# A change to a kernel

A Trainium2 kernel in raw Bass for eight cores. Each change is traced through the code before it is run; then its result is given, and at the end why.

## The inputs

From the reference program:

~~~python
kernel_name = 'mk_cond_seq_d4_seqx_r4_31fcd0'
~~~

The reference program's inputs, by name, type and shape, before any split over the cores:

~~~text
x: float32 [16, 256, 256]
cond_2048: float32 [16, 512]
mask_BxSx1_fk1: float32 [16, 256, 1]
mask_BxS_ff1: float32 [16, 256]
mask_BxS_ik0: int32 [16, 256]
L0_cond_ln_w: float32 [256]
L0_cond_ln_b: float32 [256]
L0_cond_Wq: float32 [256, 256]
L0_cond_bq: float32 [256]
L0_cond_Wk: float32 [256, 256]
L0_cond_bk: float32 [256]
L0_cond_Wv: float32 [256, 256]
L0_cond_bv: float32 [256]
L0_cond_W_emb: float32 [512, 512]
L0_cond_b_emb: float32 [512]
L0_cond_ln2_w: float32 [256]
L0_cond_ln2_b: float32 [256]
L0_cond_W_out: float32 [256, 256]
L0_cond_b_out: float32 [256]
L1_cond_norm_w: float32 [256]
L1_cond_norm_b: float32 [256]
L1_cond_q_w: float32 [256, 256]
L1_cond_q_b: float32 [256]
L1_cond_k_w: float32 [256, 256]
L1_cond_k_b: float32 [256]
L1_cond_v_w: float32 [256, 256]
L1_cond_v_b: float32 [256]
L1_cond_emb_w: float32 [512, 512]
L1_cond_emb_b: float32 [512]
L1_cond_sb_norm_w: float32 [256]
L1_cond_sb_norm_b: float32 [256]
L1_cond_out_w: float32 [256, 256]
L1_cond_out_b: float32 [256]
L2_cond_norm_scale: float32 [256]
L2_cond_norm_bias: float32 [256]
L2_cond_Wq: float32 [256, 256]
L2_cond_bq: float32 [256]
L2_cond_Wk: float32 [256, 256]
L2_cond_bk: float32 [256]
L2_cond_Wv: float32 [256, 256]
L2_cond_bv: float32 [256]
L2_cond_film_emb_W: float32 [512, 512]
L2_cond_film_emb_b: float32 [512]
L2_cond_film_norm_scale: float32 [256]
L2_cond_film_norm_bias: float32 [256]
L2_cond_film_out_W: float32 [256, 256]
L2_cond_film_out_b: float32 [256]
L3_cond_ln_g: float32 [256]
L3_cond_ln_b: float32 [256]
L3_cond_ada_w: float32 [768, 512]
L3_cond_ada_b: float32 [768]
L3_cond_in_proj_w: float32 [1024, 256]
L3_cond_conv_w: float32 [512, 4]
L3_cond_conv_b: float32 [512]
L3_cond_x_proj_w: float32 [96, 512]
L3_cond_dt_proj_w: float32 [512, 64]
L3_cond_dt_proj_b: float32 [512]
L3_cond_A_log: float32 [512, 16]
L3_cond_D_param: float32 [512]
L3_cond_out_proj_w: float32 [256, 512]
~~~

## The kernel

This version passes the check below. Parts that the changes do not touch are left out, as marked.

~~~python
from contextlib import ExitStack
import numpy as np
import concourse.bass as bass
from concourse import mybir
F32 = mybir.dt.float32
BF16 = mybir.dt.bfloat16
I32 = mybir.dt.int32
ALU = mybir.AluOpType
ACT = mybir.ActivationFunctionType
AX = mybir.AxisListType
P = 128
CORES = 8
B, T, D = 2, 256, 256
E = 512
TT = T // P
FT = D // P
KE = E // P
BT = B * T
EPS = 1e-5
LANES = range(B)
LINEAR_STEP = {0: 0, 2: 1}
HEADS = (8, 16, 16)
DI, N, RANK, TAPS = 2 * D, 16, 64, 4
MT = DI // P
# ... lines 25 to 27 left out
BLOCKS = BT // P
SH = HEADS[1]
DH = D // SH
# ... lines 31 to 45 left out
VECTORS = tuple((f"{n}{l}", FT) for l in range(3) for n in ("ln_w", "ln_b")) \
# ... lines 47 to 49 left out
    + (("conv", MT * TAPS), ("conv_b", MT), ("dt_b", MT), ("d", MT), ("a_log", MT * N),
       ("keep0", B * TT), ("keep1", B * TT))
VECTOR_COLUMNS = sum(w for _, w in VECTORS)
ROWS = {0: ("bq", "bv", "b_out"), 1: ("bv", "b_out"), 2: ("bq", "bv", "b_out")}
class Signal:
    def __init__(self, sem, per=1):
        self.sem, self.per = sem, per
    def nth(self, step, n):
        return step * self.per + n
class Turn(Signal):
    def __init__(self, sem, lane):
        super().__init__(sem, B)
# ... lines 62 to 64 left out
def wait(eng, signal, step, n=1):
    eng.wait_ge(signal.sem, signal.nth(step, n))
# ... lines 67 to 74 left out
def shaped(view, shape):
    names = "abcdef"[:len(shape)]
    sizes = dict(zip(names, shape))
    return view.rearrange(f"p ({' '.join(names)}) -> p {' '.join(names)}", **sizes)
class Cutter:
    def __init__(self, keep):
        self.keep, self.at = keep, {}
    def cut(self, store, shape, partitions=P):
# ... lines 83 to 86 left out
def stay_warm(pe, spare, ident, n):
    for _ in range(n):
        pe.matmul(spare[:, 0:P], ident[:], ident[:], start=True, stop=True)
class Persistent:
    def __init__(self, nc, ctx):
        def sb(name, shape, dt=F32):
            return ctx.enter_context(nc.sbuf_tensor(name, shape, dt))
        self.x = sb("x_rows", [P, B * TT, D])
        self.ident = sb("ident", [P, P])
        self.vectors = sb("vectors", [P, VECTOR_COLUMNS])
        self.col = columns_of(self.vectors)
        self.mod_scale = [sb(f"mod_scale{l}", [P, FT, B]) for l in range(4)]
        self.mod_shift = [sb(f"mod_shift{l}", [P, FT, B]) for l in range(4)]
        self.in_w = sb("in_w", [P, FT, 2 * DI])
        self.x_w = sb("x_w", [P, MT, XR])
        self.dt_w = sb("dt_w", [RANK, DI])
        self.gate = sb("gate", [P, B, D])
        self.out_w = sb("out_w", [P, MT, D])
        self.gated_out_w = sb("gated_out_w", [P, B, MT, D])
# ... lines 106 to 108 left out
        self.eps = sb("eps", [P, TT])
# ... lines 110 to 113 left out
        self.psum = ctx.enter_context(nc.psum_tensor("psum", [P, 8 * BT], F32))
        self.mamba_w_in = ctx.enter_context(nc.semaphore("mamba_w_in"))
        self.stored = ctx.enter_context(nc.semaphore("stored"))
def attention_layers(nc, ctx, a, keep):
# ... lines 118 to 122 left out
    def lanes_cut(store, *shape):
        return [cutter.cut(store, shape) for _ in LANES]
    def lanes(name, shape, dt=F32):
        return [sb(f"{name}_{p}", shape, dt) for p in LANES]
    def sem(name):
        return ctx.enter_context(nc.semaphore(name))
    def signals(name, per=1):
        return [Signal(sem(f"{name}_{p}"), per) for p in LANES]
    def turns(name):
        both = sem(f"{name}_by_lane")
        return [Turn(both, p) for p in LANES]
    x, ident, col = keep.x, keep.ident, keep.col
# ... lines 135 to 138 left out
    row = [{n: row_store[l][:, i, :] for i, n in enumerate(ROWS[l])} for l in range(3)]
    key_mask = [sb("key_mask0", [P, B, T]), None, sb("key_mask2", [P, B, T], I32)]
    keep2_raw = sb("keep2_raw", [P, B * TT], I32)
    keep2 = sb("keep2", [P, B * TT])
    keep_row = [col["keep0"], col["keep1"], keep2[:]]
    block_mask = [sb("block_mask0", [P, P]), None, sb("block_mask2", [P, P])]
    cond = sb("cond", [P, KE, B])
    cond_wide = sb("cond_wide", [P, KE, HEAD_ROWS])
    pick = sb("pick", [P, B])
    pick_wide = sb("pick_wide", [P, B, P])
    emb_rows = [sb(f"emb_rows{l}", [P, (3 if l == 3 else 2) * D]) for l in range(4)]
    emb = [sb(f"emb{l}", [P, 2 * FT, B]) for l in range(4)]
    gain = [sb(f"gain{l}", [P, FT, B]) for l in range(4)]
# ... lines 152 to 157 left out
    feats = lanes_cut("feats", FT, T)
    mask_bias = lanes("mask_bias", [P, T])
    k_feats = lanes_cut("linear", FT, T)
# ... lines 161 to 166 left out
    q_feats = lanes_cut("heads", FT, T)
# ... lines 168 to 171 left out
    mask_pad = lanes("mask_pad", [P, T])
    k_pad = lanes_cut("scores", GROUPS_OF_HEADS, T)
    q_pad = lanes_cut("scores", GROUPS_OF_HEADS, T)
# ... lines 175 to 179 left out
    probs = [t[:, at:at + HG * T].rearrange("p (h s t) -> p h s t", h=HG // 2, s=TT)
             for t, at in ((flat[0], HG * T), (flat[1], HG * T), (flat[2], 0), (flat[2], HG * T))]
    y_heads = [flat[p][:, 0:HG * T].rearrange("p (g t) -> p g t", t=T) for p in LANES]
# ... lines 183 to 185 left out
    def upper(bank):
        return bank[:, 512:1024]
    emb_bank = [upper(bank) for bank in (bank_b[1], bank_a[0], bank_b[1], bank_a[0])]
    emb_ps = [upper(bank)[:, 0:2 * FT * B].rearrange("p (m b) -> p m b", b=B)
              for bank in (bank_b[1], bank_b[1], bank_a[0], bank_b[1])]
    gate_bank = upper(bank_a[1])
    gate_ps = upper(bank_b[0]).rearrange("p (b d) -> p b d", b=B)
    key_slot, query_slot = [bank_a[0], bank_b[0]], [bank_b[0], bank_b[0]]
    def block_in(slot, m):
        return (upper(slot) if m else slot)[:, 0:T]
# ... lines 196 to 200 left out
    def by_feat(bank):
        return bank[:, 0:FT * T].rearrange("p (f t) -> p f t", f=FT)
    def by_row(bank):
        return bank[:, 0:TT * D].rearrange("p (t f) -> p t f", t=TT)
    def by_group(bank):
        return bank[:].rearrange("p (g t) -> p g t", g=GROUPS_OF_HEADS)
    def by_pair(bank):
        return bank[:].rearrange("p (h s t) -> p h s t", h=HG // 2, s=TT)
# ... lines 209 to 227 left out
        sem(n) for n in ("cond_ready", "emb_rowed", "emb_copied", "emb_done", "mod_step"))
    pad_made, key_prepared = turns("pad_made"), signals("key_prepared")
    gate_done, gate_ready, rate_step = (sem(n) for n in ("gate_done", "gate_ready", "rate_step"))
    N_FILLS = 3 * B
# ... lines 232 to 255 left out
    def turn_rows(pe, target, source, done):
# ... lines 257 to 259 left out
        last.then_inc(done.sem, 1)
    def project_rows(pe, target, source, weight, done):
# ... lines 262 to 265 left out
        last.then_inc(done.sem, 1)
    def project_feats(pe, bank, source, weight, done):
        for m in range(FT):
            for k in range(FT):
                last = pe.matmul(by_feat(bank)[:, m, :], weight[:, k, m * P:(m + 1) * P], source[:, k, :],
                                 start=(k == 0), stop=(k == FT - 1))
        last.then_inc(done.sem, 1)
# ... lines 273 to 359 left out
    def project_blocks(pe, p, target, n, done, blocks):
        for m in blocks:
# ... lines 362 to 364 left out
            last.then_inc(done[p].sem, 1)
    def head_rows(tile, j, g):
        return tile[j * HEAD_ROWS:(j + 1) * HEAD_ROWS, g, :]
    def scores(pe, slots, left, right, g, done):
# ... lines 369 to 373 left out
        last.then_inc(done.sem, 1)
# ... lines 375 to 473 left out
    def scalar_begin(act, l):
        for p in LANES:
            wait(act, x_turned[p], l)
            for f in range(FT):
                last = act.activation(feats[p][:, f, :], by_feat(bank_a[p])[:, f, :], ACT.Identity,
                                      bias=col[f"ln_b{l}"][:, f:f + 1], scale=col[f"ln_w{l}"][:, f:f + 1])
            last.then_inc(feats_ready[p].sem, 1)
    def scalar_end(act, l):
        act.wait_ge(mod_step, MOD_STEPS * (l + 1))
        for p in LANES:
            wait(act, h_turned[p], l)
            for f in range(FT):
                last = act.activation(feats[p][:, f, :], h_turn[l][p][:, f, :], ACT.Silu,
                                      bias=keep.mod_shift[l][:, f, p:p + 1], scale=keep.mod_scale[l][:, f, p:p + 1])
            last.then_inc(h_ready[p].sem, 1)
    def scalar_linear(act, l):
        i = LINEAR_STEP[l]
        act.activation(warm[:], keep.eps[:], ACT.Exp)
        for p in LANES:
            wait(act, k_masked[p], i)
            for f in range(FT):
                last = act.activation(k_feats[p][:, f, :], k_feats[p][:, f, :], ACT.Exp, bias=k_negmax[p][:, f:f + 1],
# ... lines 496 to 498 left out
        act.activation(q_rows[0][:], q_rows[0][:], ACT.Exp).then_inc(q_exp[0].sem, 1)
        if l == 2:
            scale_values(act, 0, l, v_rows[0], by_row(upper(bank_a[0])))
        for p in LANES:
            wait(act, k_turned[p], i)
            act.activation(k_rows[p][:], by_row(bank_b[p]), ACT.Copy).then_inc(k_ready[p].sem, 1)
        wait(act, q_shifted[1], i)
        act.activation(q_rows[1][:], q_rows[1][:], ACT.Exp).then_inc(q_exp[1].sem, 1)
        for p in LANES:
            wait(act, q_turned[p], i)
            act.activation(q_feats[p][:], by_feat(upper(bank_b[p])), ACT.Copy).then_inc(q_ready[p].sem, 1)
        if l == 0:
            act.activation(keep.decay_rate[:], col["a_log"], ACT.Exp).then_inc(rate_step, 1)
        act.activation(warm[:], keep.eps[:], ACT.Silu)
        if l == 0:
            copy_rows(act, 0)
    def scale_values(act, p, l, rows_out, source):
        wait(act, v_done[p], l)
        for t in range(TT):
            last = act.activation(rows_out[:, t], source[:, t], ACT.Copy, scale=keep_row[l][:, p * TT + t:p * TT + t + 1])
        last.then_inc(v_scaled[p].sem, 1)
    def copy_rows(act, l):
        act.wait_ge(emb_rowed, l + 1)
        last = act.activation(emb_rows[l][:, 0:2 * D], emb_bank[l], ACT.Copy)
        if l == 3:
            last = act.activation(emb_rows[l][:, 2 * D:3 * D], gate_bank[:, 0:D], ACT.Copy)
        last.then_inc(emb_copied, 1)
    def prepare_keys(act, p):
        wait(act, pad_made[p], 0)
        for g in range(GROUPS_OF_HEADS):
            act.activation(k_pad[p][:, g, :], mask_pad[p][:], ACT.Identity, bias=col["bk1"][:, g:g + 1],
                           scale=col["other_rows"][:, g % 2:g % 2 + 1]).then_inc(key_prepared[p].sem, 1)
    def scalar_softmax(act):
        for p in LANES:
            for g in range(GROUPS_OF_HEADS):
                wait(act, query_done[p], 0, g // 2 + 1)
                act.activation(q_pad[p][:, g, :], block_in(query_slot[p], g // 2), ACT.Identity, bias=col["bq1"][:, g:g + 1],
                               scale=col["data_rows"][:, g % 2:g % 2 + 1]).then_inc(query_ready[p].sem, 1)
            if p == 0:
                prepare_keys(act, 1)
        act.activation(warm[:], keep.eps[:], ACT.Exp)
        for p in LANES:
            scale_values(act, p, 1, v_heads[p][:, :, :, 0:DH], heads_of(by_row(value_slot[p])))
        for p in LANES:
            for u in range(PAIRS_OF_HEADS):
# ... lines 544 to 549 left out
                act.activation(probs[n % len(probs)], by_pair(score_ring[n % len(score_ring)]), ACT.Exp)\
                   .then_inc(exp_ready[p].sem, 1)
        wait(act, pv_done[1], 0, GROUPS_OF_HEADS)
        act.activation(y_heads[1][:, 2:4, :], by_group(head_slot)[:, 2:4, :], ACT.Copy).then_inc(yh_ready[1].sem, 1)
        act.activation(warm[:], keep.eps[:], ACT.Silu)
    def modulate(dve, l):
# ... lines 556 to 558 left out
        dve.tensor_tensor(emb[l][:], emb_ps[l], col[f"emb_b{l}"].unsqueeze(2).broadcast_to([P, 2 * FT, B]), ALU.add)\
           .then_inc(mod_step, 1)
        dve.wait_ge(mod_step, n + 1)
        dve.tensor_scalar(gain[l][:], emb[l][:, scale, :], 1.0, None, ALU.add).then_inc(mod_step, 1)
        dve.wait_ge(mod_step, n + 2)
        dve.tensor_tensor(keep.mod_scale[l][:], gain[l][:], col[f"mod_w{l}"].unsqueeze(2).broadcast_to([P, FT, B]),
                          ALU.mult).then_inc(mod_step, 1)
        dve.tensor_tensor(gain[l][:], gain[l][:], col[f"mod_b{l}"].unsqueeze(2).broadcast_to([P, FT, B]), ALU.mult)\
           .then_inc(mod_step, 1)
        dve.wait_ge(mod_step, n + 4)
        dve.tensor_tensor(keep.mod_shift[l][:], gain[l][:], emb[l][:, shift, :], ALU.add).then_inc(mod_step, 1)
    def row_stats(dve, p, source, done):
# ... lines 571 to 575 left out
        last.then_inc(done.sem, 1)
    def row_norm(dve, p, l, source, rstd_done, done):
        wait(dve, rstd_done, l)
        for t in range(TT):
            last = dve.tensor_scalar(rows[p][:, t, :], source[:, t, :], mean_var[p][:, t, 0:1], rstd[p][:, t:t + 1],
                                     ALU.subtract, ALU.mult)
        last.then_inc(done.sem, 1)
    def gpsimd_bias(pool, l):
        for p in LANES:
# ... lines 585 to 590 left out
            pool.tensor_tensor(v_bias[p][:], row[l]["bv"].unsqueeze(1).broadcast_to([P, TT, D]),
                               keep_row[l][:, p * TT:(p + 1) * TT].unsqueeze(2).broadcast_to([P, TT, D]), ALU.mult)\
                .then_inc(bias_kept[p].sem, 1)
    def gpsimd_values(pool, p, l, scaled, bias):
        wait(pool, v_scaled[p], l - 1)
        wait(pool, bias_kept[p], l)
        pool.tensor_tensor(scaled, scaled, bias, ALU.add).then_inc(v_ready[p].sem, 1)
# ... lines 598 to 603 left out
    def row_rstd(pool, p, l, stats_done, done, nth):
        wait(pool, stats_done, l)
        pool.tensor_tensor(rstd[p][:], mean_var[p][:, :, 1], keep.eps[:], ALU.add).then_inc(eps_added[p], 1)
        pool.wait_ge(eps_added[p], nth)
        pool.tensor_tensor(rstd[p][:], rstd[p][:], keep.minus_half[:], ALU.pow).then_inc(done.sem, 1)
# ... lines 609 to 611 left out
    def add_bias(dve, l):
        for p in LANES:
            dve.tensor_tensor(x_lane(p), x_lane(p), row[l]["b_out"].unsqueeze(1).broadcast_to([P, TT, D]), ALU.add)\
               .then_inc(bias_added[p].sem, 1)
    def add_x(dve, l, p):
        wait(dve, out_done[p], l)
        wait(dve, bias_added[p], l)
        dve.tensor_tensor(x_lane(p), h_out[l][p], x_lane(p), ALU.add).then_inc(x_ready[p].sem, 1)
# ... lines 620 to 626 left out
    def vector_end(dve, l):
# ... lines 628 to 644 left out
        if l == 0:
            dve.wait_ge(rate_step, 1)
            dve.tensor_scalar(keep.decay_rate[:], keep.decay_rate[:], -1.0, None, ALU.mult).then_inc(rate_step, 1)
        if l == 2:
# ... lines 649 to 651 left out
            dve.tensor_tensor(keep.gate[:], gate_ps, gate_b[:].unsqueeze(1).broadcast_to([P, B, D]), ALU.add)\
# ... lines 653 to 660 left out
    def vector_linear(dve, l):
# ... lines 662 to 669 left out
        for p in LANES:
            if l == 0:
                dve.tensor_scalar(mask_bias[p][:], key_mask[l][:, p, :], 1.0, 1e6, ALU.subtract, ALU.mult)\
                   .then_inc(mask_made[p].sem, 1)
            else:
                dve.tensor_scalar(mask_bias[p][:], key_mask[l][:, p, :], 1.0, -1e30, ALU.is_equal, ALU.mult)\
                   .then_inc(mask_made[p].sem, 1)
        for p in LANES:
            wait(dve, k_done[p], i)
            wait(dve, mask_made[p], i)
            for f in range(FT):
                last = dve.scalar_tensor_tensor(k_feats[p][:, f, :], by_feat(bank_b[p])[:, f, :],
                                                col[f"bk{l}"][:, f:f + 1], mask_bias[p][:], ALU.add, ALU.add)
# ... lines 683 to 685 left out
        for p in LANES:
            wait(dve, q_done[p], i)
            dve.tensor_tensor(q_rows[p][:], by_row(bank_a[p]), row[l]["bq"].unsqueeze(1).broadcast_to([P, TT, D]),
                              ALU.add).then_inc(q_read[p].sem, 1)
# ... lines 690 to 693 left out
            dve.tensor_tensor(by_head(q_rows[p][:], heads), by_head(q_rows[p][:], heads),
                              q_max[p][:, 0:n_q].unsqueeze(2).broadcast_to([P, n_q, dh]), ALU.subtract)\
               .then_inc(q_shifted[p].sem, 1)
            if p == 0:
                for lane in LANES:
                    wait(dve, k_exp[lane], i)
                    dve.reciprocal(k_sum[lane][:], k_sum[lane][:]).then_inc(k_inverted[lane].sem, 1)
                    if v_first:
                        wait(dve, k_inverted[lane], i)
                        for f in range(FT):
                            last = dve.tensor_scalar(k_feats[lane][:, f, :], k_feats[lane][:, f, :],
                                                     k_sum[lane][:, f:f + 1], None, ALU.mult)
                        last.then_inc(k_normed[lane].sem, 1)
        for p in (LANES if l == 0 else (1,)):
# ... lines 708 to 711 left out
            for t in range(TT):
                last = dve.scalar_tensor_tensor(v_rows[p][:, t, :], by_row(upper(bank_a[p]))[:, t, :],
                                                keep_row[l][:, p * TT + t:p * TT + t + 1], v_bias[p][:, t, :],
                                                ALU.mult, ALU.add)
            last.then_inc(v_ready[p].sem, 1)
        for p in LANES:
# ... lines 718 to 720 left out
            if v_first:
                last = dve.tensor_tensor(att[p][:], got, block_mask[l][:].unsqueeze(1).broadcast_to([P, FT, P]),
                                         ALU.mult)
            else:
                for f in range(FT):
                    last = dve.scalar_tensor_tensor(att[p][:, f, :], got[:, f, :], k_sum[p][:, f:f + 1],
                                                    block_mask[l][:], ALU.mult, ALU.mult)
            last.then_inc(att_ready[p].sem, 1)
        for p in LANES:
            wait(dve, q_exp[p], i)
            dve.tensor_reduce(q_rsum[p][:, 0:n_q], by_head(q_rows[p][:], heads), AX.X, ALU.add)\
# ... lines 732 to 734 left out
        for p in LANES:
            wait(dve, y_done[p], i)
            wait(dve, q_inverted[p], i)
            dve.tensor_tensor(by_head(y[p][:], heads), by_head(by_row(bank_b[p]), heads),
                              q_rsum[p][:, 0:n_q].unsqueeze(2).broadcast_to([P, n_q, dh]), ALU.mult)\
               .then_inc(y_ready[p].sem, 1)
    def pad_key_mask(dve):
        dve.wait_ge(mask_in[1], 16 * B)
        for p in LANES:
            dve.tensor_scalar(mask_pad[p][:], mask_pad[p][:], 1.0, 1e6, ALU.subtract, ALU.mult).then_inc(pad_made[p].sem, 1)
    def vector_softmax(dve):
        l = 1
        def keys(p):
            for g in range(GROUPS_OF_HEADS):
                wait(dve, key_done[p], 0, g // 2 + 1)
                wait(dve, key_prepared[p], 0, g + 1)
                dve.scalar_tensor_tensor(k_pad[p][:, g, :], block_in(key_slot[p], g // 2), col["data_rows"][:, g % 2:g % 2 + 1],
                                         k_pad[p][:, g, :], ALU.mult, ALU.add).then_inc(key_ready[p].sem, 1)
# ... lines 753 to 758 left out
        def shift_query(p):
            wait(dve, max_turned[p], 0)
            dve.tensor_tensor(q_pad[p][:], by_group(max_slot[p]), q_pad[p][:], ALU.add).then_inc(query_shifted[p].sem, 1)
# ... lines 762 to 778 left out
    def divide_heads(dve, p, half):
# ... lines 780 to 786 left out
        ins = dve.tensor_tensor(y[p][:, :, half * P:(half + 1) * P].rearrange("p t (h e) -> p t h e", e=DH),
                                got[:, :, 0:DH].rearrange("p (t h) e -> p t h e", t=TT),
                                rsum.rearrange("p (t h) -> p t h", t=TT).unsqueeze(3).broadcast_to([P, TT, SH // 2, DH]), ALU.mult)
        if half == 1:
            ins.then_inc(y_ready[p].sem, 1)
    def sync_program(sp):
# ... lines 793 to 810 left out
        sp.dma_start(keep.in_w[:], k_tiles(a["in_w"])).then_inc(keep.mamba_w_in, 16)
# ... lines 812 to 817 left out
    def gpsimd_program(pool):
        n = [0]
        def make(ins):
            n[0] += 1
            ins.then_inc(made, 1)
# ... lines 823 to 826 left out
        make(pool.memset(keep.eps[:], EPS))
        make(pool.memset(keep.minus_half[:], -0.5))
        for j in range(KE):
            pool.memset(cond_wide[:, j, B:HEAD_ROWS], 0.0).then_inc(filled, 1)
        make(pool.memset(pick[:], 0.0))
        for j in range(KE):
            make(pool.affine_select(out=pick[:], in_=pick[:], compare_op=ALU.not_equal, fill=1.0,
                                    base=-j * HEAD_ROWS, pattern=[[-1, B]], channel_multiplier=1))
        make(pool.tensor_copy(pick_wide[:], pick[:].unsqueeze(2).broadcast_to([P, B, P])))
        gpsimd_rstd(pool, 0, "x")
        for l in (0, 2):
            dh = D // HEADS[l]
            make(pool.memset(block_mask[l][:], 1.0))
            view = block_mask[l][:].rearrange("p (h e) -> p h e", e=dh)
            make(pool.affine_select(out=view, in_=view, compare_op=ALU.is_ge, fill=0.0, base=0,
                                    pattern=[[-dh, P // dh], [0, dh]], channel_multiplier=1))
            make(pool.affine_select(out=view, in_=view, compare_op=ALU.is_ge, fill=0.0, base=dh - 1,
# ... lines 844 to 847 left out
        wait(pool, bias_kept[B - 1], 0)
# ... lines 849 to 892 left out
    def scalar_program(act):
# ... lines 894 to 897 left out
        act.activation(cond_wide[:, :, 0:B], cond[:], ACT.Silu).then_inc(cond_ready, 1)
# ... lines 899 to 930 left out
TILE_GROUPS = (ENDS,
               ((TWO, 4, 2), (FOUR, 0, 4), (TWO, 10, 2), (FOUR, 6, 4), (TWO, 12, 2), (LOW, 14, 2)),
               ((HIGH, 12, 2), (TWO, 14, 2), (FOUR, 0, 4), (TWO, 4, 2), (FOUR, 6, 4), (TWO, 10, 2)),
               ENDS)
GROUPS = [(m,) + group for m in range(MT) for group in TILE_GROUPS[m]]
SPREADS = ((0, 4), (4, 2), (6, 4), (10, 2), (12, 4), (12, 2), (14, 2))
SHARES = {FOUR: (FOUR, LOW, HIGH), TWO: (TWO,), LOW: (FOUR, LOW), HIGH: (FOUR, HIGH)}
def first_state(g):
    return sum(count for _, _, _, count in GROUPS[0:g])
def scanned_first(g):
# ... lines 941 to 946 stand in the diff
def mamba(nc, ctx, a, keep, x_turned, out):
    l = 3
    ND, NH, NS = 6, 3, 3
    WHOLE_PAIRS = MT * PAIRS - TAIL // 2
    WHOLE = MT * N - TAIL
    cutter = Cutter(keep)
    def cut(store, *shape):
        return cutter.cut(store, shape)
    def sb(name, shape, dt=F32):
        return ctx.enter_context(nc.sbuf_tensor(name, shape, dt))
    def sem(name):
        return ctx.enter_context(nc.semaphore(name))
    col, ident, x = keep.col, keep.ident, keep.x
    feats = cut("w1_vo", FT, BT)
    u_act, z_act = cut("w1_padded", MT, BT), cut("emb_w0", MT, BT)
# ... lines 962 to 965 left out
    dt = [cut("emb_w2", BT) for _ in range(2)]
    dtu_t = [cut("emb_w2", BLOCKS, P) for _ in range(2)]
    b_t = sb("b_t", [P, BLOCKS, N])
    m_warm = sb("m_warm", [P, TT])
    spread = [cut("w0" if i < 4 else "y", BLOCKS, P) if i < 5 else sb(f"spread{i}", [P, BLOCKS, P]) for i in range(len(SPREADS))]
    decay = [cut("w2", BT) if i < 4 else sb(f"decay{i}", [P, BT]) for i in range(ND)]
    state = [cut("linear", 2, BT) for _ in range(NH)]
    seen = [cut("emb_w3", 2, BT) for _ in range(NS)]
    y_rows = cut("y", BLOCKS, P)
    y_gated = cut("heads", MT, BT)
    out_rows = cut("feats", B * TT, D)
    fours, twos = keep.psum[:, 0:4 * BT], keep.psum[:, 4 * BT:6 * BT]
    y_bank, front = shaped(keep.psum[:, 6 * BT:7 * BT], (BLOCKS, P)), keep.psum[:, 7 * BT:8 * BT]
# ... lines 979 to 996 stand in the diff
    dtu_turned, dtu_t_ready = sem("dtu_turned"), sem("dtu_t_ready")
    reset, decay_ready, inflow_done, state_ready, seen_ready = (
        sem(n) for n in ("reset", "decay_ready", "inflow_done", "state_ready", "seen_ready"))
    part_ready, part_seen, last_seen = sem("part_ready"), sem("part_seen"), sem("last_seen")
    skip_ready = sem("skip_ready")
# ... lines 1002 to 1007 stand in the diff
        return view.rearrange("p (b t) -> p b t", b=B)
    def block_columns(view, k):
        return view.rearrange("p (t k) -> p t k", k=BLOCKS)[:, :, k]
    def place_of(g):
        place = GROUPS[g][1]
        return {FOUR: fours, TWO: twos, LOW: fours[:, 0:2 * BT], HIGH: fours[:, 2 * BT:4 * BT]}[place]
    def inflow_view(s):
        g, n = STATES[s]
# ... lines 1016 to 1022 stand in the diff
            mask, shape = keep.row_mask4, [P, BLOCKS, QUARTER, 4]
        else:
            view = spread[i][:].rearrange("p k (t j) -> p k t j", j=2)
# ... lines 1026 to 1032 stand in the diff
        eng.tensor_tensor(dtu[:], dt[m % 2][:], u_act[:, m, :], ALU.mult).then_inc(dtu_ready, 1)
    PART_PAIRS = range(WHOLE_PAIRS, MT * PAIRS)
    def lane_columns(b):
        return slice(b * T, (b + 1) * T)
    def c_pair(q):
        n = STATES[2 * q][1]
        return c_rep[:, n:n + 2, :]
    def see_part(eng, b, q):
        at = lane_columns(b)
        return eng.tensor_tensor(seen[q % NS][:, :, at], state[q % NH][:, :, at], c_pair(q)[:, :, at], ALU.mult)
    def sync_program(sp):
# ... lines 1044 to 1049 left out
        for b in LANES:
            sp.wait_ge(out_ready, b + 1)
            sp.dma_start(out[b].rearrange("(t p) d -> p t d", p=P), out_rows[:, b * TT:(b + 1) * TT, :])\
              .then_inc(keep.stored, 16)
        sp.wait_ge(keep.stored, 16 * B)
    def gpsimd_program(pool):
        for j in range(ND):
            pool.memset(by_element(decay[j][:])[:, :, 0:1], 0.0).then_inc(reset, 1)
        pool.wait_ge(keep.mamba_w_in, 16 * 4)
        pool.wait_ge(conv_begun, 1)
        for b in LANES:
# ... lines 1061 to 1070 stand in the diff
                if q == WHOLE_PAIRS:
                    break
                if m == 0:
                    pool.wait_ge(c_in[j], 16)
                pool.wait_ge(state_ready, 2 * q + 2)
                if q >= NS:
                    pool.wait_ge(y_added, q - NS + 1)
                pool.tensor_tensor(seen[q % NS][:], state[q % NH][:], c_pair(q), ALU.mult)\
                    .then_inc(seen_ready, 1)
        for q in PART_PAIRS:
            pool.wait_ge(part_ready, 2 * (q - WHOLE_PAIRS) + 2)
            pool.wait_ge(y_added, q - NS + 1)
            see_part(pool, 0, q).then_inc(part_seen, 1)
    def tensor_program(pe):
        def project_in(out_tile, e, done):
            for k in range(FT):
                last = pe.matmul(out_tile, keep.in_w[:, k, e * P:(e + 1) * P], feats[:, k, :],
                                 start=(k == 0), stop=(k == FT - 1))
# ... lines 1089 to 1098 stand in the diff
              .then_inc(dbl_done, 1)
        def project_dt(m):
            if m >= 3:
                pe.wait_ge(y_ready, m - 2)
            pe.matmul(dt_bank(m), keep.dt_w[:, m * P:(m + 1) * P], dt_rows[:], start=True, stop=True)\
              .then_inc(dt_done, 1)
        def turn_b():
            for k in range(BLOCKS):
                last = pe.transpose(b_bank[:, k, :], block_columns(bc_rows[RANK:RANK + N, :], k),
                                    ident[RANK:RANK + N, RANK:RANK + N])
            last.then_inc(b_turned, 1)
        def turn_dtu(m):
            pe.wait_ge(dtu_ready, m + 1)
            for k in range(BLOCKS):
                last = pe.transpose(front[:, k * P:(k + 1) * P], block_columns(dtu[:], k), ident[:])
            last.then_inc(dtu_turned, 1)
# ... lines 1115 to 1121 stand in the diff
            rows_each = QUARTER if count == 4 else 2 * QUARTER
            for k in range(BLOCKS):
                for r in range(P // rows_each):
                    at = slice(r * rows_each, (r + 1) * rows_each)
                    tile = place_of(g)[:, r * BT:(r + 1) * BT]
                    target = tile.rearrange("p (t k j) -> p t k j", k=BLOCKS, j=count)[:, :, k, :]
                    last = pe.matmul(target, dtu_t[m % 2][at, k, :], spread[i][at, k, :], start=True, stop=True)
            last.then_inc(inflow_done, 1)
        def add_y(q):
            m, j = divmod(q, PAIRS)
# ... lines 1132 to 1137 stand in the diff
                    pe.matmul(y_bank[:, k, :], u_act[:, m, k * P:(k + 1) * P], ident[:], is_transpose=True,
                              start=(k == 0), stop=(k == BLOCKS - 1), skip_group_check=True)
            for i in range(2):
                for k in range(BLOCKS):
                    last = pe.matmul(y_bank[:, k, :], seen[q % NS][:, i, k * P:(k + 1) * P], ident[:], is_transpose=True,
                                     start=False, stop=(k == BLOCKS - 1), skip_group_check=True)
            last.then_inc(y_added, 1)
        def add_part(b, q):
            for i in range(2):
                for k in range(b * TT, (b + 1) * TT):
                    last = pe.matmul(y_bank[:, k, :], seen[q % NS][:, i, k * P:(k + 1) * P], ident[:], is_transpose=True,
                                     start=False, stop=True, skip_group_check=True)
            return last
        def turn_y(m):
# ... lines 1152 to 1155 left out
            for k in range(BLOCKS):
                last = pe.matmul(front[:, k * P:(k + 1) * P], y_rows[:, k, :], ident[:], is_transpose=True,
# ... lines 1158 to 1165 left out
        def project_out(b, m):
            for t in range(TT):
                last = pe.matmul(out_bank[b][:, t, :], y_gated[:, m, b * T + t * P:b * T + (t + 1) * P],
                                 keep.gated_out_w[:, b, m, :], start=(m == 0 and t == 0),
                                 stop=(m == MT - 1 and t == TT - 1), skip_group_check=True)
            if m == MT - 1:
                last.then_inc(out_done, 1)
        pe.wait_ge(keep.mamba_w_in, 16 * 4)
        for b in LANES:
            pe.wait_ge(feats_ready, b + 1)
# ... lines 1176 to 1194 stand in the diff
                if m + 1 == MT and n == 4:
                    turn_y(m - 1)
                for g in group_at(s):
                    if g + 1 < len(GROUPS):
                        make_inflow(g + 1)
# ... lines 1200 to 1208 stand in the diff
                else:
                    if n == 8:
                        pe.wait_ge(gated, B)
                        pe.wait_ge(y_ready, 3)
                    if n in (8, 9, 10):
                        project_out(0, n - 8)
                    if n == 12:
                        pe.wait_ge(state_ready, N * m + 12)
                    if n in (12, 13, 14):
                        project_out(1, n - 12)
        for i, q in enumerate(PART_PAIRS):
# ... lines 1220 to 1235 left out
    def scalar_program(act):
        def soften(m, part):
            bias = col["dt_b"][:, m:m + 1]
            if part == 0:
                act.wait_ge(dt_done, m + 1)
                act.activation(soft[:], dt_bank(m), ACT.Abs, bias=bias).then_inc(soft_step, 1)
                if m > 0:
                    act.activation(dt_bank(m), dt_bank(m), ACT.Relu, bias=bias).then_inc(relu_ready, 1)
            if part == 1:
                act.wait_ge(soft_step, 3 * m + 1)
                act.activation(soft[:], soft[:], ACT.Exp, scale=-1.0).then_inc(soft_step, 1)
            if part == 2:
                act.wait_ge(soft_step, 3 * m + 2)
                act.activation(soft[:], soft[:], ACT.Ln, bias=1.0).then_inc(soft_step, 1)
        def copy_dtu(m):
            act.wait_ge(dtu_turned, m + 1)
            act.activation(dtu_t[m % 2][:].rearrange("p k d -> p (k d)"), front[:], ACT.Copy).then_inc(dtu_t_ready, 1)
        def copy_y(m):
            act.wait_ge(y_added, PAIRS * (m + 1))
            act.activation(y_rows[:], y_bank[:], ACT.Copy).then_inc(y_copied, 1)
        def copy_y_last(b):
            blocks = slice(b * TT, (b + 1) * TT)
            act.wait_ge(y_added, WHOLE_PAIRS + 1 + b)
            act.activation(y_rows[:, blocks, :], y_bank[:, blocks, :], ACT.Copy).then_inc(y_copied, 1)
        def make_skip(m):
            act.activation(u_act[:, m, :], u_act[:, m, :], ACT.Copy, scale=col["d"][:, m:m + 1]).then_inc(skip_ready, 1)
        for b in LANES:
            wait(act, x_turned[b], l)
            for f in range(FT):
# ... lines 1265 to 1295 stand in the diff
                act.wait_ge(reset, ND)
            for n in range(N):
                s = m * N + n
                if s >= ND:
                    act.wait_ge(state_ready, s - ND + 1)
# ... lines 1301 to 1335 stand in the diff
               .then_inc(relu_ready, 1)
        def make_dt(m):
            dve.wait_ge(soft_step, 3 * m + 3)
            dve.wait_ge(relu_ready, m + 1)
            dve.tensor_tensor(dt[m % 2][:], dt_bank(m), soft[:], ALU.add).then_inc(dt_ready, 1)
        def scan(m, n):
            s = m * N + n
            for g in group_at(s):
                dve.wait_ge(inflow_done, g + 1)
            dve.wait_ge(decay_ready, s + 1)
            if n % 2 == 0 and s // 2 >= NH:
                dve.wait_ge(seen_ready, s // 2 - NH + 1)
            dve.tensor_tensor_scan(state[s // 2 % NH][:, n % 2, :], decay[s % ND][:], inflow_view(s), 0.0,
                                   ALU.mult, ALU.add).then_inc(state_ready, 1)
        def scan_part(b, n):
            s, at = (MT - 1) * N + n, lane_columns(b)
            if b == 0:
                for g in group_at(s):
                    dve.wait_ge(inflow_done, g + 1)
                dve.wait_ge(decay_ready, s + 1)
                if n % 2 == 0:
                    dve.wait_ge(seen_ready, s // 2 - NH + 1)
            dve.tensor_tensor_scan(state[s // 2 % NH][:, n % 2, at], decay[s % ND][:, at], inflow_view(s)[:, at], 0.0,
# ... lines 1359 to 1378 stand in the diff
                if 0 < m < MT - 1 and n == 14:
                    finish_y(m - 1)
        for b in LANES:
            for n in range(N - TAIL, N):
                scan_part(b, n)
        dve.wait_ge(part_ready, 2 * TAIL)
        dve.wait_ge(c_in[PAIRS - 1], 16)
# ... lines 1386 to 1391 stand in the diff
                              z_act[:, MT - 1, lane_columns(b)], ALU.mult).then_inc(lane_ready, 1)
        for b in LANES:
            dve.wait_ge(out_done, b + 1)
            dve.tensor_tensor(out_rows[:, b * TT:(b + 1) * TT, :], x[:, b * TT:(b + 1) * TT, :], out_bank[b], ALU.add)\
               .then_inc(out_ready, 1)
    return sync_program, gpsimd_program, tensor_program, scalar_program, vector_program
def network(nc, a, out):
    with ExitStack() as ctx:
        keep = Persistent(nc, ctx)
        x_turned, first = attention_layers(nc, ctx, a, keep)
        last = mamba(nc, ctx, a, keep, x_turned, out)
        with nc.Block() as block:
            @block.sync
            def _(sp):
# ... lines 1406 to 1408 left out
            def _(pool):
# ... lines 1410 to 1412 left out
            def _(pe):
# ... lines 1414 to 1416 left out
            def _(act):
# ... lines 1418 to 1420 left out
            def _(dve):
# ... lines 1422 to 1424 left out
def kernel(**inputs):
# ... lines 1426 to 1428 left out
    arrays = [{} for _ in range(CORES)]
# ... lines 1430 to 1434 left out
    def split(name, layout=lambda v: v):
        return [layout(given[name][c * B:(c + 1) * B]) for c in range(CORES)]
    def columns(v):
        return v.reshape(-1, P).T
    layer = [
        dict(zip(("ln_w", "ln_b", "q", "bq", "k", "bk", "v", "bv", "out", "b_out", "emb_w", "emb_b", "mod_w", "mod_b"),
                 (given[f"L{l}_cond_{n}"] for n in names)))
        for l, names in enumerate((
# ... lines 1443 to 1458 left out
    def padded_mask(m):
        rows = np.ones((len(m), HG, HEAD_ROWS, T), m.dtype)
        for g in range(2):
            rows[:, :, mask_row(g)] = m[:, None]
        return rows.reshape(len(m), P, T)
# ... lines 1464 to 1467 left out
    ssm = {n: given[f"L3_cond_{n}"] for n in ("ln_g", "ln_b", "ada_w", "ada_b", "in_proj_w", "conv_w", "conv_b", "x_proj_w",
                                              "dt_proj_w", "dt_proj_b", "A_log", "D_param", "out_proj_w")}
    vector = {f"{n}{l}": columns(layer[l][n]) for l in range(3) for n in ("ln_w", "ln_b", "emb_b", "mod_w", "mod_b")}
    vector.update(bk0=columns(layer[0]["bk"]), bk2=columns(layer[2]["bk"]), bq1=columns(pad_bias["bq"]),
                  bk1=columns(pad_bias["bk"]), data_rows=columns(which.reshape(-1)), other_rows=columns(1 - which.reshape(-1)))
    vector.update(emb_b3=columns(ssm["ada_b"][0:2 * D]), mod_w3=columns(ssm["ln_g"]), mod_b3=columns(ssm["ln_b"]),
                  conv=ssm["conv_w"].reshape(MT, P, TAPS).transpose(1, 0, 2).reshape(P, MT * TAPS),
                  conv_b=columns(ssm["conv_b"]), dt_b=columns(ssm["dt_proj_b"]), d=columns(ssm["D_param"]),
                  a_log=ssm["A_log"].reshape(MT, P, N).transpose(1, 0, 2).reshape(P, MT * N))
    keep_rows = {"keep0": split("mask_BxSx1_fk1", columns), "keep1": split("mask_BxS_ff1", columns)}
    vectors = [np.concatenate([keep_rows[n][c] if n in keep_rows else vector[n] for n, _ in VECTORS], axis=1)
               for c in range(CORES)]
    a = {
# ... lines 1481 to 1488 left out
        "emb_w": [tensor(f"emb_w{l}", [layer[l]["emb_w"] if l < 3 else ssm["ada_w"].T]) for l in range(4)],
# ... lines 1490 to 1493 left out
        "in_w": tensor("in_proj", [ssm["in_proj_w"].T]), "x_w": tensor("x_proj", [ssm["x_proj_w"].T]),
        "dt_w": tensor("dt_proj", [ssm["dt_proj_w"].T]), "out_w": tensor("out_proj", [ssm["out_proj_w"].T]),
        "c_dram": nc.dram_tensor("c_rows", (N, BT), F32).ap(),
    }
    out = nc.dram_tensor("out", (B, T, D), F32, kind="ExternalOutput").ap()
# ... lines 1499 to 1501 left out
~~~

## The check

Each version is built for the chip and then run in the instruction-level simulator with its race detector on. The run must end, and the outputs must be finite and agree with the reference within bounds. A version can fail by a data race, a semaphore race, a deadlock, NaN or inf, wrong values, a read of memory that it has not written, or a refusal by the build. The simulator fills memory that was never written with NaN and refuses most reads of bytes that still belong to an earlier tile.

## Change 1, to the kernel above

~~~diff
--- before.py
+++ after.py
@@ -941,6 +941,7 @@
     earlier = [i for i in range(g) if GROUPS[i][1] in SHARES[GROUPS[g][1]]]
     return first_state(earlier[-1] + 1) if earlier else 0
 STATES = [(g, GROUPS[g][2] + j) for g in range(len(GROUPS)) for j in range(GROUPS[g][3])]
+DVE_SPREADS, POOL_SPREADS = (1, 2), (0, 3, 4, 5, 6)
 PAIRS = N // 2
 LAG = 2
 TAIL = 4
@@ -979,18 +980,17 @@
     def bank(i):
         return fours[:, i * BT:(i + 1) * BT] if i < 4 else twos[:, (i - 4) * BT:(i - 3) * BT]
     feat_bank = fours[:, 0:2 * BT].rearrange("p (b f t) -> p b f t", b=B, f=FT)
-    x_bank = [bank(2), bank(3), bank(4), bank(5)]
-    z_bank = [bank(0), bank(1), bank(2), bank(3)]
     dbl_bank = y_bank[:].rearrange("p k d -> p (k d)")
+    z_bank = [bank(2), dbl_bank, front, front]
     b_bank = bank(5)[:, 0:BLOCKS * N].rearrange("p (k n) -> p k n", n=N)
     lane_bank = [bank(4)[:, 0:T], dbl_bank[:, 0:T]]
     out_bank = [half.rearrange("p (t d) -> p t d", d=D) for half in (front, bank(5))]
     gated, feats_ready = sem("gated"), sem("m_feats_ready")
-    x_done, z_done, conv_begun, conv_step, conv_ready = (
-        sem(n) for n in ("x_done", "z_done", "conv_begun", "conv_step", "conv_ready"))
+    x_done, z_done, conv_begun, conv_step, z_kept = (
+        sem(n) for n in ("x_done", "z_done", "conv_begun", "conv_step", "z_kept"))
     u_ready, z_ready = sem("u_ready"), sem("z_ready")
     dbl_done, bc_copied = sem("dbl_done"), sem("bc_copied")
-    b_turned, b_ready, spread_ready = sem("b_turned"), sem("b_ready"), sem("spread_ready")
+    b_turned, b_ready, pool_spread, dve_spread = sem("b_turned"), sem("b_ready"), sem("pool_spread"), sem("dve_spread")
     c_out, c_in = sem("c_out"), [sem(f"c_in{j}") for j in range(N // 2)]
     dt_done, soft_step, relu_ready, dt_ready, dtu_ready = (
         sem(n) for n in ("dt_done", "soft_step", "relu_ready", "dt_ready", "dtu_ready"))
@@ -1002,6 +1002,16 @@
     y_added, y_copied, y_summed, y_ready = sem("y_added"), sem("y_copied"), sem("y_summed"), sem("y_ready")
     lane_summed, lane_ready = sem("lane_summed"), sem("lane_ready")
     out_done, out_ready = sem("m_out_done"), sem("m_out_ready")
+    X_PIECES = [(m, b) for b in LANES for m in (0, 1)] + [(2, None), (3, None)]
+    CONV_ORDER = [(piece, late) for b in LANES for late in range(1, TAPS) for piece in X_PIECES[2 * b:2 * b + 2]] \
+        + [(X_PIECES[4 + i], late) for i, late in ((0, 1), (0, 2), (1, 1), (0, 3), (1, 2), (1, 3))]
+    CONV_DONE = {m: max(i for i, (piece, _) in enumerate(CONV_ORDER) if piece[0] == m) + 1 for m in range(MT)}
+    def x_piece(m, b):
+        return bank(m - 2) if b is None else bank(2 + 2 * b + m)[:, 0:T]
+    def u_piece(m, b):
+        return u_act[:, m, :] if b is None else u_act[:, m, b * T:(b + 1) * T]
+    def taps_of(view, b):
+        return by_element(view) if b is None else view.unsqueeze(1)
     def dt_bank(m):
         return bank(4) if m == 0 else front[:]
     def by_element(view):
@@ -1016,7 +1026,7 @@
         return place_of(g).rearrange("p (t j) -> p t j", j=GROUPS[g][3])[:, :, s - first_state(g)]
     def group_at(s):
         return [g for g in range(len(GROUPS)) if first_state(g) == s]
-    def spread_b(eng, i):
+    def spread_b(eng, i, done):
         first, count = SPREADS[i]
         if count == 4:
             view = spread[i][:].rearrange("p k (t j) -> p k t j", j=4)
@@ -1026,7 +1036,7 @@
             mask, shape = keep.row_mask2, [P, BLOCKS, 2 * QUARTER, 2]
         eng.tensor_tensor(view, b_t[:, :, first:first + count].unsqueeze(2).broadcast_to(shape),
                           mask[:].unsqueeze(1).unsqueeze(3).broadcast_to(shape), ALU.mult)\
-           .then_inc(spread_ready, 1)
+           .then_inc(done, 1)
     def make_dtu(eng, m):
         eng.wait_ge(dt_ready, m + 1)
         eng.wait_ge(u_ready, m + 1)
@@ -1061,10 +1071,10 @@
             pool.tensor_tensor(keep.gated_out_w[:, b], keep.out_w[:],
                                keep.gate[:, b, :].unsqueeze(1).broadcast_to([P, MT, D]), ALU.mult).then_inc(gated, 1)
         pool.wait_ge(b_ready, 1)
-        for i in range(len(SPREADS)):
-            if i == 1:
+        for i in POOL_SPREADS:
+            if i == POOL_SPREADS[1]:
                 pool.wait_ge(dtu_ready, 1)
-            spread_b(pool, i)
+            spread_b(pool, i, pool_spread)
         for m in range(MT):
             for j in range(PAIRS):
                 q = m * PAIRS + j
@@ -1089,10 +1099,9 @@
             last.then_inc(done, 1)
         def project_lane(b, m):
             for k in range(FT):
-                last = pe.matmul(x_bank[m][:, b * T:(b + 1) * T], keep.in_w[:, k, m * P:(m + 1) * P],
+                last = pe.matmul(x_piece(m, b), keep.in_w[:, k, m * P:(m + 1) * P],
                                  feats[:, k, b * T:(b + 1) * T], start=(k == 0), stop=(k == FT - 1))
-            if b == B - 1:
-                last.then_inc(x_done, 1)
+            last.then_inc(x_done, 1)
         def project_dbl(m):
             pe.wait_ge(u_ready, m + 1)
             pe.matmul(dbl_bank[0:XR, :], keep.x_w[:, m, :], u_act[:, m, :], start=(m == 0), stop=(m == MT - 1))\
@@ -1115,7 +1124,10 @@
         def make_inflow(g):
             m, _, first, count = GROUPS[g]
             i = SPREADS.index((first, count))
-            pe.wait_ge(spread_ready, i + 1)
+            if i in DVE_SPREADS:
+                pe.wait_ge(dve_spread, DVE_SPREADS.index(i) + 1)
+            else:
+                pe.wait_ge(pool_spread, POOL_SPREADS.index(i) + 1)
             pe.wait_ge(dtu_t_ready, m + 1)
             if scanned_first(g) > 0:
                 pe.wait_ge(state_ready, scanned_first(g))
@@ -1132,6 +1144,8 @@
             pe.wait_ge(seen_ready, q + 1)
             if j == 0 and m > 0:
                 pe.wait_ge(y_copied, m)
+            if q == 0:
+                pe.wait_ge(z_kept, 1)
             if j == 0:
                 pe.wait_ge(skip_ready, m + 1)
                 for k in range(BLOCKS):
@@ -1176,19 +1190,19 @@
             for m in (0, 1):
                 project_lane(b, m)
         for m in (2, 3):
-            project_in(x_bank[m], m, x_done)
-        for m in (0, 1):
-            project_in(z_bank[m], MT + m, z_done)
-        for m in range(MT):
+            project_in(x_piece(m, None), m, x_done)
+        project_dbl(0)
+        project_in(z_bank[0], MT, z_done)
+        for m in (1, 2, 3):
             project_dbl(m)
         pe.wait_ge(bc_copied, 1)
         project_dt(0)
         turn_b()
-        for m in (2, 3):
-            project_in(z_bank[m], MT + m, z_done)
+        project_in(z_bank[1], MT + 1, z_done)
         turn_dtu(0)
-        pe.wait_ge(z_ready, MT)
+        pe.wait_ge(z_ready, 1)
         make_inflow(0)
+        project_in(z_bank[2], MT + 2, z_done)
         for m in range(MT):
             for n in range(N):
                 s = m * N + n
@@ -1200,9 +1214,14 @@
                 if n % 2 == 0 and s // 2 >= LAG:
                     add_y(s // 2 - LAG)
                 if m + 1 < MT:
-                    if n == 1:
+                    if m == 0 and n == 0:
+                        pe.wait_ge(z_kept, 2)
+                        project_in(z_bank[3], MT + 3, z_done)
+                    if n == (3 if m == 0 else 1):
+                        if m == 0:
+                            pe.wait_ge(z_kept, 3)
                         project_dt(m + 1)
-                    if n == 9:
+                    if n == (11 if m == 0 else 9):
                         turn_dtu(m + 1)
                     if m > 0 and n == 12:
                         turn_y(m - 1)
@@ -1265,31 +1284,39 @@
                 last = act.activation(feats[:, f, b * T:(b + 1) * T], feat_bank[:, b, f, :], ACT.Identity,
                                       bias=keep.mod_shift[l][:, f, b:b + 1], scale=keep.mod_scale[l][:, f, b:b + 1])
             last.then_inc(feats_ready, 1)
-        for m in range(MT):
-            act.wait_ge(x_done, m + 1)
-            act.activation(u_act[:, m, :], x_bank[m], ACT.Identity, bias=col["conv_b"][:, m:m + 1],
+        def first_tap(i):
+            m, b = X_PIECES[i]
+            act.wait_ge(x_done, i + 1)
+            act.activation(u_piece(m, b), x_piece(m, b), ACT.Identity, bias=col["conv_b"][:, m:m + 1],
                            scale=col["conv"][:, m * TAPS + TAPS - 1:m * TAPS + TAPS]).then_inc(conv_begun, 1)
         def make_u(m):
-            act.wait_ge(conv_ready, m + 1)
+            act.wait_ge(conv_step, CONV_DONE[m])
             act.activation(u_act[:, m, :], u_act[:, m, :], ACT.Silu).then_inc(u_ready, 1)
         def make_z(m):
             act.wait_ge(z_done, m + 1)
             act.activation(z_act[:, m, :], z_bank[m], ACT.Silu).then_inc(z_ready, 1)
-        for m in (0, 1):
-            make_u(m)
-        for m in (0, 1):
-            make_z(m)
-        for m in (2, 3):
-            make_u(m)
+        def keep_z(m):
+            act.wait_ge(z_done, m + 1)
+            act.activation(z_act[:, m, :], z_bank[m], ACT.Copy).then_inc(z_kept, 1)
+        def gate_kept_z():
+            act.wait_ge(z_kept, 3)
+            act.activation(z_act[:, 1:4, :], z_act[:, 1:4, :], ACT.Silu).then_inc(z_ready, 1)
+            act.activation(m_warm[:], keep.eps[:], ACT.Exp)
+        for i in range(5):
+            first_tap(i)
+        make_u(0)
+        first_tap(5)
+        make_u(1)
+        make_u(2)
+        make_z(0)
+        make_u(3)
         act.activation(m_warm[:], keep.eps[:], ACT.Exp)
         soften(0, 0)
         act.wait_ge(b_turned, 1)
         act.activation(b_t[:], b_bank, ACT.Copy).then_inc(b_ready, 1)
         for part in (1, 2):
             soften(0, part)
-        for m in (2, 3):
-            make_z(m)
-        copy_dtu(0)
+        keep_z(1)
         for m in range(MT):
             act.wait_ge(dt_ready, m + 1)
             if m == 0:
@@ -1301,35 +1328,40 @@
                 act.activation(by_element(decay[s % ND][:])[:, :, 1:T], by_element(dt[m % 2][:])[:, :, 1:T], ACT.Exp,
                                scale=keep.decay_rate[:, m * N + STATES[s][1]:m * N + STATES[s][1] + 1]).then_inc(decay_ready, 1)
                 if m + 1 < MT:
-                    if n in (5, 6, 8):
-                        soften(m + 1, (5, 6, 8).index(n))
-                    if n == 14:
+                    steps = (7, 8, 9) if m == 0 else (5, 6, 8)
+                    if n in steps:
+                        soften(m + 1, steps.index(n))
+                    if m == 1 and n == 11:
+                        gate_kept_z()
+                    if n == (12 if m == 1 else 14):
                         copy_dtu(m + 1)
                     if n == 15:
                         make_skip(m + 1)
-                if m == 0 and n == 2:
+                if m == 0 and n == 1:
+                    copy_dtu(0)
+                if m == 0 and n == 3:
+                    keep_z(2)
                     make_skip(0)
+                if m == 0 and n == 5:
+                    keep_z(3)
                 if m > 0 and n == 7:
                     copy_y(m - 1)
         for b in LANES:
             copy_y_last(b)
     def vector_program(dve):
-        for pair in range(0, MT, 2):
-            for tap in range(TAPS - 2, -1, -1):
-                late = TAPS - 1 - tap
-                for m in (pair, pair + 1):
-                    if late == 1:
-                        dve.wait_ge(conv_begun, m + 1)
-                    else:
-                        dve.wait_ge(conv_step, 2 * pair + 2 * (late - 2) + (m - pair) + 1)
-                    view = by_element(u_act[:, m, :])[:, :, late:T]
-                    ins = dve.scalar_tensor_tensor(view, by_element(x_bank[m])[:, :, 0:T - late],
-                                                   col["conv"][:, m * TAPS + tap:m * TAPS + tap + 1], view,
-                                                   ALU.mult, ALU.add)
-                    if tap == 0:
-                        ins.then_inc(conv_ready, 1)
-                    else:
-                        ins.then_inc(conv_step, 1)
+        done = {}
+        for i, (piece, late) in enumerate(CONV_ORDER):
+            m, b = piece
+            if late == 1:
+                dve.wait_ge(conv_begun, X_PIECES.index(piece) + 1)
+            else:
+                dve.wait_ge(conv_step, done[piece])
+            tap = TAPS - 1 - late
+            view = taps_of(u_piece(m, b), b)[:, :, late:T]
+            dve.scalar_tensor_tensor(view, taps_of(x_piece(m, b), b)[:, :, 0:T - late],
+                                     col["conv"][:, m * TAPS + tap:m * TAPS + tap + 1], view,
+                                     ALU.mult, ALU.add).then_inc(conv_step, 1)
+            done[piece] = i + 1
         def make_relu(m):
             dve.wait_ge(soft_step, 1)
             dve.tensor_scalar(dt_bank(m), dt_bank(m), col["dt_b"][:, m:m + 1], 0.0, ALU.add, ALU.max)\
@@ -1359,20 +1391,23 @@
                                    ALU.mult, ALU.add).then_inc(part_ready, 1)
         def finish_y(m):
             dve.wait_ge(y_summed, m + 1)
+            dve.wait_ge(z_ready, 1 if m == 0 else 2)
             dve.tensor_tensor(y_gated[:, m, :], front[:], z_act[:, m, :], ALU.mult).then_inc(y_ready, 1)
         dve.wait_ge(dbl_done, MT)
         dve.tensor_copy(xr_rows[:], dbl_bank[0:XR, :]).then_inc(bc_copied, 1)
         make_relu(0)
         make_dt(0)
         make_dtu(dve, 0)
+        for i in DVE_SPREADS:
+            spread_b(dve, i, dve_spread)
         for m in range(MT):
             for n in range(N):
                 if m * N + n == WHOLE:
                     break
                 scan(m, n)
-                if m + 1 < MT and n == 6:
+                if m + 1 < MT and n == (9 if m == 0 else 6):
                     make_dt(m + 1)
-                if m + 1 < MT and n == 7:
+                if m + 1 < MT and n == (10 if m == 0 else 7):
                     make_dtu(dve, m + 1)
                 if m == MT - 1 and n == 6:
                     finish_y(m - 1)
@@ -1386,6 +1421,7 @@
         dve.wait_ge(y_added, MT * PAIRS - NS)
         for q in PART_PAIRS:
             see_part(dve, 1, q).then_inc(last_seen, 1)
+        dve.wait_ge(z_ready, 2)
         for b in LANES:
             dve.wait_ge(lane_summed, b + 1)
             dve.tensor_tensor(y_gated[:, MT - 1, lane_columns(b)], lane_bank[b],
~~~

### Trace

1. The hunks, in order.
 - A constant `DVE_SPREADS, POOL_SPREADS = (1, 2), (0, 3, 4, 5, 6)`.
 - PSUM map: `x_bank` is gone; `z_bank = [bank(2), dbl_bank, front, front]`. `conv_ready` and `spread_ready` go; `z_kept`, `pool_spread` and `dve_spread` arrive.
 - `X_PIECES`, `CONV_ORDER`, `CONV_DONE`, `x_piece`, `u_piece`, `taps_of`.
 - `spread_b` takes its semaphore; the pool loop covers five spreads.
 - PE: `x_done` per piece, a split wait in `make_inflow`, a `z_kept` wait in `add_y(0)`, z projections moved, new trips for `project_dt(1)` and `turn_dtu(1)`.
 - ACT: `first_tap`, `keep_z`, `gate_kept_z`, `copy_dtu(0)` moved to n=1.
 - DVE: a new convolution loop, two spreads, `z_ready` waits, later `make_dt(1)` and `make_dtu(1)`.

2. Piece tables. `X_PIECES` is (0,0),(1,0),(0,1),(1,1),(2,None),(3,None), in banks 2, 3, 4, 5, 0, 1. PE issues four `project_lane` and two `project_in`, so `x_done` reaches 6 in exactly that order. `CONV_ORDER` has 18 entries: 1-6 lane 0, 7-12 lane 1, then (2)1, (2)2, (3)1, (2)3, (3)2, (3)3. Hence `CONV_DONE` = {0: 11, 1: 12, 2: 16, 3: 18}. Entry 11 is the third tap of (0,1), and (0,0) ended at 5, so both lanes of m=0 are covered.

3. Do the taps order their own read-modify-writes? Entry 3, (0,0) late 2, waits `conv_step` for `done[(0,0)]`=1. Entry 16 waits for 14; entry 18 waits for 17. Late 1 waits `conv_begun` at the piece index plus one. All `conv_step` increments come from DVE, whose queue the Trainium skill's PSUM page calls strict FIFO, so a count names a prefix. Operands: u piece in SBUF, x piece in PSUM, one PSUM input only. This is legal.

4. Can ACT and DVE lock here? ACT runs `first_tap` 0-4, `make_u(0)` (needs 11), `first_tap(5)`, `make_u(1)` (12), `make_u(2)` (16). Entry 15 needs `conv_begun` 6, from `first_tap(5)`, which needs only entry 11 first. Entry 16 follows 15. `make_z(0)` needs `z_done` 1, which PE sends after `project_dbl(0)`, gated by `u_ready` 1. `make_u(3)` needs 18. No cycle appears.

5. Banks at the front end. Banks 0 and 1 hold `feat_bank`; `project_in(x_piece(2, None), ...)` follows `pe.wait_ge(feats_ready, 2)`, and that increment sits on ACT's last read. Banks 4 and 5 take lane 1 after the same wait. Bank 2 is rewritten by z0 after `project_dbl(0)` waited `u_ready` 1, so all reads of (0,0) are past. `project_dt(0)` in bank 4 and `turn_b` in bank 5 follow `u_ready` 4 and `bc_copied`. DVE and ACT meet on a piece's bank only through `conv_begun`.

6. Bank 6. `dbl_bank` is read by `dve.tensor_copy(xr_rows...)`, which raises `bc_copied`; PE waits for it before `project_in(z_bank[1], MT + 1, z_done)`. ACT reads z1 in `keep_z(1)` at `z_done` 2. The first later writer is `add_y(0)`, with `pe.wait_ge(z_kept, 1)` ahead of its matmuls. That closes bank 6.

7. Bank 7, trip by trip. `turn_dtu(0)` writes `front`; ACT reads it at n=1 and raises `dtu_t_ready` 1; `make_inflow(0)` waits for that, and only then is z2 projected. At PE m=0, n=0, `z_kept` 2 precedes z3; ACT reaches `keep_z(2)` at n=3. At n=3 PE waits `z_kept` 3 and writes dt(1); ACT reaches `keep_z(3)` at n=5. Each owner of `front` leaves before the next enters.

8. Do those stalls deadlock? ACT trips 0-5 have s < ND=6, so no `state_ready` wait stands before `keep_z(3)`. `keep_z(2)` needs `z_done` 3, sent before the PE loop. `keep_z(3)` needs `z_done` 4, which needs only `z_kept` 2. PE's `make_inflow(1)` at n=0 stands earlier; it may need a spread or early scans, which depend on decays ACT has already issued. `ENDS` is left out, so its place is not checked; the spreads depend on neither z2 nor z3.

9. Middle of m=0. ACT at n=7 needs `dt_done` 2 and `state_ready` 2. Softening ends at n=9, after decay 9, needing `state_ready` 4. DVE calls `make_dt(1)` after scan 9, needing `soft_step` 6: satisfied by ACT's n=9 trip. `make_dtu` at n=10 precedes PE's n=11 `turn_dtu(1)`. ACT `copy_dtu(1)` at n=14 needs `state_ready` 9, already reachable. `soft` is rewritten for m=1 after `dt_ready` 1.

10. Does DVE read `b_t` too soon? `spread_b(dve, i, dve_spread)` has no `b_ready` wait, and that is the suspicious place. ACT issues the `b_t` copy, then Exp and Ln of `soften(0, ...)`. `make_dt(0)` waits `soft_step` 3, raised by Ln. ACT is strict FIFO by the skill, and `soft_step` 3 is sent on completion of an instruction after the copy on that queue. DVE itself is past that wait when it spreads. The order therefore holds without `b_ready`.

11. Other operands of that spread: SBUF only, three free dimensions with broadcasts, the form `divide_heads` already gives DVE. Spread 1 uses `row_mask2`, spread 2 `row_mask4`; the mask writes are left out. PE waits `dve_spread` 1 or 2 for indices 1 and 2, and `pool_spread` 1-5 for 0, 3, 4, 5, 6. Separate semaphores with one producer each keep the counts unambiguous.

12. Gate values. z0 gets Silu at once (`z_ready` 1); `gate_kept_z` applies Silu in place to z1-z3 at m=1, n=11, after `z_kept` 3, raising `z_ready` 2. `finish_y(0)` waits 1, the others 2, and the last lane products follow `dve.wait_ge(z_ready, 2)`. The z values are each activated once.

13. Later trips. `make_skip(0)` at n=3 follows `copy_dtu(0)`, hence DVE's read of `u_act`; PE's `project_dbl` reads precede `turn_dtu(0)`. `copy_dtu(2)` at m=1, n=12 needs `turn_dtu(2)` from PE n=9 and is only earlier than before. The front waits inside `turn_y` are left out; an earlier copy cannot worsen them.

14. Weighing: no printed line leaves an access unordered or a wait unmet. The riskiest new access is DVE's read of `b_t`, closed by `dve.wait_ge(soft_step, 3 * m + 3)` in `make_dt(0)`. The residual risk is the mask writes and `ENDS`, which are left out. The forecast is a pass.

Verdict before the run: it passes the check (chance of passing: 85 in 100).

### Result

The version passed the check. It also gave the right result on a Trainium2 chip.

## Why change 1 passed

A near version failed with a data race:

~~~text
PsumBankConflict: PSUM bank conflict (core 0): Activation READ(psum) and the earlier PE WRITE(psum) both use PSUM bank 2, partitions 0-31, and nothing orders them: the earlier instruction is PE instruction #510 and engine Activation is only synchronized with PE instructions through #508.
Prior Instruction I-993 :  PE Matmult out=[dt.float32@psum_set+1280:[[4096, 128], [1, 256]]] in=[dt.float32@store_w1_vo_set+512:[[1024, 128], [1, 256]], dt.float32@in_w_set+1152:[[2048, 128], [1, 128]]] start_tensor_calc=False stop_tensor_calc=True tile_size=(128, 128) tile_position=(0, 0)  update:S[x_done]++1
[cut]
~~~

From that version to this one:

~~~diff
--- before.py
+++ after.py
@@ -982,5 +982,5 @@
     feat_bank = fours[:, 0:2 * BT].rearrange("p (b f t) -> p b f t", b=B, f=FT)
     dbl_bank = y_bank[:].rearrange("p k d -> p (k d)")
-    z_bank = [bank(0), dbl_bank, front, front]
+    z_bank = [bank(2), dbl_bank, front, front]
     b_bank = bank(5)[:, 0:BLOCKS * N].rearrange("p (k n) -> p k n", n=N)
     lane_bank = [bank(4)[:, 0:T], dbl_bank[:, 0:T]]
@@ -1008,5 +1008,5 @@
     CONV_DONE = {m: max(i for i, (piece, _) in enumerate(CONV_ORDER) if piece[0] == m) + 1 for m in range(MT)}
     def x_piece(m, b):
-        return bank(2 + m) if b is None else bank(2 + b)[:, m * T:(m + 1) * T]
+        return bank(m - 2) if b is None else bank(2 + 2 * b + m)[:, 0:T]
     def u_piece(m, b):
         return u_act[:, m, :] if b is None else u_act[:, m, b * T:(b + 1) * T]
~~~

The easiest place to break was the early start of the convolution. `last.then_inc(x_done, 1)` now fires after every piece, so `first_tap(0)` may read piece (0,0) while PE is writing piece (1,0). In the kernel before the change, lane halves shared a bank, but `if b == B - 1:` held back `x_done` until both halves were written.

What keeps the passing version right is `return bank(m - 2) if b is None else bank(2 + 2 * b + m)[:, 0:T]`. The four lane pieces lie in banks 2, 3, 4 and 5, and the whole pieces in 0 and 1. A count of 1 on `x_done` then covers everything PE has put in bank 2.

The near version used `bank(2 + b)[:, m * T:(m + 1) * T]`. Pieces (0,0) and (1,0) were two halves of bank 2. The message names the write at `psum_set+1280`, which is 1024 + 256: piece (1,0), PE #510. Activation was synchronized only through #508; the reader is likely `first_tap(0)`.

The deciding rule is the message's and the skill's PSUM page's: engines collide by bank and quadrant, even at disjoint columns.

`z_bank[0]` moved to bank 2 because bank 0 now holds piece (2, None). PE writes it after `pe.wait_ge(u_ready, m + 1)` in `project_dbl(0)`, hence after convolution entry 11.

The trace in hindsight. The forecast was right. Steps 2 and 5 decided it: six pieces in six banks, each read after its own `x_done` count, and bank 2 reused only after `u_ready` 1. Neither step asks whether Activation's early read could meet PE's next write in one bank, which is how the near version failed. Step 14 instead ranks the `b_t` read as riskiest; its closure through `soft_step` 3 holds.

No step of it fails.

Step 8 left `ENDS` open, step 11 the mask writes, and step 13 the waits inside `turn_y`. The pass, in the simulator and on the chip, settles those three doubts for this version.

To carry over. When a change signals readers after each part of a PSUM result rather than after the whole, check that the part written next lies in a different bank or quadrant from the part being read, or that its writer waits for that read, since disjoint columns of one bank and quadrant still collide.
